# A change to a kernel

A Trainium2 kernel in Tile for eight cores. Each change is traced through the code before it is run; then its result is given, and at the end why.

## The inputs

From the reference program:

~~~python
kernel_name = 'mk_seq_postln_d1_jaxref_r4_92e410'
~~~

The reference program's inputs, by name, type and shape, before any split over the cores:

~~~text
L0_attn_inputs: bfloat16 [4, 2048, 256]
L0_attn_Wq: bfloat16 [256, 256]
L0_attn_bq: bfloat16 [256]
L0_attn_Wk: bfloat16 [256, 256]
L0_attn_bk: bfloat16 [256]
L0_attn_Wv: bfloat16 [256, 256]
L0_attn_bv: bfloat16 [256]
L0_attn_Wo: bfloat16 [256, 256]
L0_attn_bo: bfloat16 [256]
L0_ffn_w_gate: bfloat16 [704, 256]
L0_ffn_w_up: bfloat16 [704, 256]
L0_ffn_w_down: bfloat16 [256, 704]
~~~

## The kernel

This version passes the check below.

~~~python
import numpy as np
import ml_dtypes
import concourse.bass as bass
from concourse import mybir
from concourse.masks import make_identity
BF = mybir.dt.bfloat16
F32 = mybir.dt.float32
I32 = mybir.dt.int32
I16 = mybir.dt.int16
AF = mybir.ActivationFunctionType
OP = mybir.AluOpType
AX = mybir.AxisListType
D = 256
S = 2048
NH = 16
HD = 16
NF = 704
NKB = 16
QTOK = 1024
CHUNKS = [4, 2, 1, 1]
TIE = 1.0 + 2.0 ** -21
def input_shard_spec():
    return {"L0_attn_inputs": (("core_a", "core_b"), None, None)}
def _split3(v):
    hi = float(np.float32(ml_dtypes.bfloat16(v)))
    mid = float(np.float32(ml_dtypes.bfloat16(v - hi)))
    lo = float(np.float32(ml_dtypes.bfloat16(v - hi - mid)))
    return hi, mid, lo
def kernel(tc, ins, outs):
    nc = tc.nc
    x_d = ins["L0_attn_inputs"]
    out_d = outs[0]
    pid = nc.partition_id()
    half = pid % 2
    with tc.sbuf_pool(name="const", bufs=1) as cp, \
            tc.sbuf_pool(name="work", bufs=2) as wp, \
            tc.sbuf_pool(name="work1", bufs=1) as w1, \
            tc.sbuf_pool(name="pexp", bufs=3) as pp:
        ident = cp.tile([128, 128], BF, name="ident")
        make_identity(nc, ident[:])
        x_sb = cp.tile([128, 16, D], BF, name="x_sb")
        xr = x_d[0, :, :].rearrange("(t p) d -> p t d", p=128)
        w_raw = {nm: cp.tile([128, 2, D], BF, name="r" + nm) for nm in ("Wk", "Wq", "Wv", "Wo")}
        brow = cp.tile([1, 4, D], BF, name="brow")
        def ld_w(eng, nm):
            eng.dma_start(out=w_raw[nm][:], in_=ins["L0_attn_" + nm][:, :].rearrange("(k p) n -> p k n", p=128))
        def ld_x(eng, i):
            eng.dma_start(out=x_sb[:, 4 * i:4 * i + 4, :], in_=xr[:, 4 * i:4 * i + 4, :])
        ld_x(nc.sync, 0)
        ld_w(nc.scalar, "Wk")
        ld_x(nc.sync, 1)
        ld_w(nc.scalar, "Wq")
        ld_x(nc.sync, 2)
        ld_x(nc.scalar, 3)
        for i, nm in enumerate(("bq", "bk", "bv", "bo")):
            (nc.sync if i % 2 else nc.scalar).dma_start(out=brow[:, i, :], in_=ins["L0_attn_" + nm][:].rearrange("(o n) -> o n", o=1))
        ld_w(nc.sync, "Wv")
        ld_w(nc.sync, "Wo")
        xres = cp.tile([128, 8, D], BF, name="xres")
        nc.sync.dma_start(out=xres[:], in_=x_d[0, bass.ds(half * QTOK, QTOK), :].rearrange("(t p) d -> p t d", p=128))
        wg_raw = cp.tile([128, 6, D], BF, name="wg_raw")
        wu_raw = cp.tile([128, 6, D], BF, name="wu_raw")
        wd_raw = cp.tile([128, 2, NF], BF, name="wd_raw")
        for t, nm in ((wg_raw, "L0_ffn_w_gate"), (wu_raw, "L0_ffn_w_up")):
            nc.sync.dma_start(out=t[:, 0:5, :], in_=ins[nm][0:640, :].rearrange("(t p) d -> p t d", p=128))
            nc.sync.dma_start(out=t[0:64, 5, :], in_=ins[nm][640:704, :])
        nc.sync.dma_start(out=wd_raw[:], in_=ins["L0_ffn_w_down"][:, :].rearrange("(t p) d -> p t d", p=128))
        U32 = mybir.dt.uint32
        pos = cp.tile([128, S], BF, name="pos")
        biasK = cp.tile([128, NH, 32], BF, name="biasK")
        biasQ = cp.tile([128, NH, 32], BF, name="biasQ")
        wkp = cp.tile([128, 2, NH, 32], BF, name="wkp")
        wqp = cp.tile([128, 2, NH, 32], BF, name="wqp")
        bvz = cp.tile([128, 2, D], BF, name="bvz")
        ones1 = cp.tile([128, 128], BF, name="ones1")
        zer = cp.tile([128, 512], BF, name="zer")
        vA = cp.tile([128, NKB, NH, 32], BF, name="vA")
        two = cp.tile([1, 8], I32, name="two")
        nc.vector.memset(pos[:], 0.0)
        nc.vector.memset(wkp[:], 0.0)
        nc.vector.memset(pos[0:1, :].bitcast(U32), 0x3F803F80)
        nc.vector.memset(biasK[:], 0.0)
        nc.vector.memset(biasK[32:33, :, 16:19], 1.0)
        nc.vector.memset(biasK[64:65, :, 19:22], 1.0)
        nc.vector.memset(wqp[:], 0.0)
        nc.vector.memset(biasQ[:], 0.0)
        nc.gpsimd.iota(two[:], [[-1, 8]], base=127, channel_multiplier=0)
        nc.gpsimd.iota(pos[32:33, :], [[128, 16], [0, 128]], base=-1920, channel_multiplier=0,
                       allow_small_or_imprecise_dtypes=True)
        nc.gpsimd.iota(pos[64:65, :], [[0, 16], [1, 128]], base=-127, channel_multiplier=0,
                       allow_small_or_imprecise_dtypes=True)
        nc.gpsimd.memset(ones1[:], 0.0)
        nc.gpsimd.memset(ones1[0:1, :], 1.0)
        nc.gpsimd.memset(bvz[:], 0.0)
        nc.gpsimd.memset(zer[:], 0.0)
        nc.gpsimd.memset(vA[:, :, :, 16:32], 0.0)
        nc.gpsimd.memset(vA[:, :, :, 16], 1.0)
        nc.vector.tensor_scalar(two[:], two[:], 23, None, OP.logical_shift_left)
        p2b = two[:].bitcast(F32).unsqueeze(2).to_broadcast([1, 8, 2])
        bq_v = biasQ[0:1].rearrange("p (m e) j -> p m e j", e=2)
        for j, c in enumerate(_split3(2.0 ** -0.5)):
            nc.vector.tensor_scalar(bq_v[:, :, 0, 16 + j:20 + j:3], p2b, c, None, OP.mult)
        nc.vector.tensor_scalar(bq_v[:, :, 1, 16:20:3], p2b, 0.5, None, OP.mult)
        hv = lambda ap: ap.rearrange("p (h d) -> p h d", d=HD)
        for k in range(2):
            nc.vector.tensor_copy(wkp[:, k, :, 0:16], hv(w_raw["Wk"][:, k, :]))
        for k in range(2):
            nc.vector.tensor_scalar(wqp[:, k, :, 0:16], hv(w_raw["Wq"][:, k, :]), 0.25, None, OP.mult)
        nc.vector.tensor_scalar(biasQ[0:1, :, 0:16], hv(brow[:, 0, :]), 0.25, None, OP.mult)
        nc.vector.tensor_copy(biasK[0:1, :, 0:16], hv(brow[:, 1, :]))
        nc.vector.tensor_copy(bvz[0:1, :, :], brow[:, 2:4, :])
        xT = cp.tile([128, 2, S], BF, name="xT")
        kT = cp.tile([128, 4, S], BF, name="kT")
        qT = cp.tile([128, 4, QTOK], BF, name="qT")
        def evac(i, out, in_):
            if i % 2 == 0:
                nc.vector.tensor_copy(out, in_)
            else:
                nc.scalar.copy(out, in_)
        ofs = nc.tensor.partition_id() % 2 * QTOK
        def k_unit(pool, Q, n, ei, tag):
            ps = pool.tile([128, 512], F32, name="kps", tag=tag)
            lw = wkp[:].rearrange("p k (q h) j -> p k q (h j)", q=4)
            lb = biasK[:].rearrange("p (q h) j -> p q (h j)", q=4)
            for k in range(2):
                nc.tensor.matmul(ps[:], lw[:, k, Q, :], xT[:, k, 512 * n:512 * n + 512], start=(k == 0), stop=False)
            nc.tensor.matmul(ps[:], lb[:, Q, :], pos[:, 512 * n:512 * n + 512], start=False, stop=True)
            evac(ei, kT[:, Q, 512 * n:512 * n + 512], ps[:])
        def q_unit(pool, Q, n, ei, tag):
            ps = pool.tile([128, 512], F32, name="qps", tag=tag)
            lw = wqp[:].rearrange("p k (q h) j -> p k q (h j)", q=4)
            lb = biasQ[:].rearrange("p (q h) j -> p q (h j)", q=4)
            for k in range(2):
                nc.tensor.matmul(ps[:], lw[:, k, Q, :], xT[:, k, bass.ds(ofs + 512 * n, 512)], start=(k == 0), stop=False)
            nc.tensor.matmul(ps[:], lb[:, Q, :], pos[:, 0:512], start=False, stop=True)
            evac(ei, qT[:, Q, 512 * n:512 * n + 512], ps[:])
        def v_unit(pool, n, ei, tag):
            ps = pool.tile([128, 2, D], F32, name="vps", tag=tag)
            for j in range(2):
                kb = 2 * n + j
                for k in range(2):
                    nc.tensor.matmul(ps[:, j, :], xT[:, k, 128 * kb:128 * kb + 128], w_raw["Wv"][:, k, :], start=(k == 0), stop=False)
                nc.tensor.matmul(ps[:, j, :], ones1[:], bvz[:, 0, :], start=False, stop=True)
            evac(ei, vA[:, 2 * n:2 * n + 2, :, 0:16], ps[:].rearrange("p t (h d) -> p t h d", d=HD))
        with tc.psum_pool(name="pro", bufs=8) as pro:
            for n in range(4):
                tp = pro.tile([128, 2, 512], BF, name="tp", tag="pro")
                for k in range(2):
                    for t in range(4):
                        nc.tensor.transpose(tp[:, k, 128 * t:128 * t + 128], x_sb[:, 4 * n + t, 128 * k:128 * k + 128], ident[:])
                evac(n, xT[:, :, 512 * n:512 * n + 512], tp[:])
                if n == 0:
                    k_unit(pro, 0, 0, 1, "pro")
            q_unit(pro, 0, 0, 0, "pro")
            k_unit(pro, 0, 1, 1, "pro")
        def quant(src, dst, F, exact, np_=128):
            G = F // 16
            dt, it = (F32, I32) if exact else (BF, I16)
            v3 = lambda ap: ap.rearrange("p (g e) -> p g e", e=16)
            am = wp.tile([128, 88], F32, name="am", tag="am")
            rc = wp.tile([128, 88], F32, name="rc", tag="rc")
            one, half_ = F * 1.04 + 65, F * 0.52 + 65
            fast = half_ if exact else F * 0.26 + 65
            yield ("d", one)
            nc.vector.tensor_reduce(am[0:np_, 0:G], v3(src), AX.X, OP.max, apply_absolute_value=True)
            yield ("d", 100)
            nc.vector.tensor_scalar(am[0:np_, 0:G], am[0:np_, 0:G], TIE / 6.0, TIE * 1e-12, OP.mult, OP.max)
            yield ("d", 100 + 6 * G)
            nc.vector.reciprocal(rc[0:np_, 0:G], am[0:np_, 0:G])
            bc = lambda t: t[0:np_, 0:G].unsqueeze(2).to_broadcast([np_, G, 16])
            if exact:
                xn = w1.tile([128, NF], dt, name="xn", tag="xnf")
                cc = w1.tile([128, NF], dt, name="cc", tag="ccf")
            else:
                xn = wp.tile([128, 2 * NF], dt, name="xn", tag="xnb")
                cc = wp.tile([128, 2 * NF], dt, name="cc", tag="ccb")
            xa, ca = xn[0:np_, 0:F], cc[0:np_, 0:F]
            yield ("d", one)
            nc.vector.tensor_tensor(v3(xa), v3(src), bc(rc), OP.mult)
            yield ("d", fast)
            nc.vector.tensor_scalar(ca.bitcast(it), xa.bitcast(it), 0x7F800000 if exact else 0x7F80, None, OP.bitwise_and)
            yield ("d", fast)
            nc.vector.tensor_scalar(ca, ca, 1.0, 1.5 * 2.0 ** 22 if exact else 96.0, OP.max, OP.mult)
            yield ("d", one if exact else half_)
            nc.vector.tensor_tensor(xa, xa, ca, OP.add)
            yield ("d", one if exact else half_)
            nc.vector.tensor_tensor(xa, xa, ca, OP.subtract)
            yield ("d", one)
            nc.vector.tensor_tensor(v3(dst), v3(xa), bc(am), OP.mult)
        wgT = cp.tile([128, 2, NF], BF, name="wgT")
        wuT = cp.tile([128, 2, NF], BF, name="wuT")
        wdT = cp.tile([128, 6, D], BF, name="wdT")
        l_all = cp.tile([128, 128], F32, name="l_all")
        res = cp.tile([128, 8, D], BF, name="res")
        out_v = out_d[:, :, :].rearrange("b s d -> (b s) d").rearrange("(r t p) d -> p r t d", p=128, t=8)
        STEP = 1120.0
        class Thread:
            def __init__(self, gen, now):
                self.gen, self.wake, self.req, self.dve, self.live = gen, now, None, None, True
        class Sched:
            LIM = 900.0
            def __init__(self):
                self.now = 0
                self.dve = 0.0
                self.free = [0, 0]
                self.threads = []
                self.last = None
                self.left = 0
                self.drain = False
            def cost(self, ns):
                self.dve = max(self.dve, self.now * STEP + 300) + ns
            def done_in(self):
                return max(1, int(np.ceil((self.dve + 300 - self.now * STEP) / STEP)))
            def release(self, *tags):
                for t in tags:
                    self.free[int(t[1])] = self.now + (0 if self.drain else self.done_in())
            def spawn(self, gen, front=False):
                th = Thread(gen, self.now)
                if front:
                    self.threads.insert(0, th)
                else:
                    self.threads.append(th)
            def turn(self, th):
                send = None
                if th.dve is not None:
                    if self.dve - self.now * STEP > self.LIM and not self.drain:
                        return False
                    self.cost(th.dve + (0 if self.last is not th else 125))
                    self.last = th
                else:
                    if th.wake > self.now and not self.drain:
                        return False
                    if th.req is not None and th.req[0]:
                        nb, pe = th.req
                        got = [i for i in range(2) if self.free[i] <= self.now][:nb]
                        if len(got) < nb or pe > self.left:
                            return False
                        self.left -= pe
                        for i in got:
                            self.free[i] = 10 ** 9
                        send = [f"m{i}" for i in got]
                try:
                    nxt = th.gen.send(send)
                except StopIteration:
                    th.live = False
                    return True
                if nxt[0] == "d":
                    th.dve, th.req = nxt[1], None
                else:
                    th.dve, th.req, th.wake = None, (nxt[1], nxt[3]), self.now + nxt[0]
                return True
            def step(self, budget):
                self.left = budget
                moved = True
                while moved:
                    moved = False
                    for th in list(self.threads):
                        if th.live and self.turn(th):
                            moved = True
                            if self.drain and th.req is not None and not th.req[0]:
                                pass
                    self.threads = [t for t in self.threads if t.live]
                    if self.drain:
                        break
                self.now += 1
        sc = Sched()
        with tc.psum_pool(name="sps", bufs=1, reuse_waits="tile") as sps, \
                tc.psum_pool(name="pvp", bufs=1, reuse_waits="tile") as pvp, \
                tc.psum_pool(name="mps", bufs=1, reuse_waits="tile") as mps, \
                tc.manual_schedule(engines={mybir.EngineType.PE, mybir.EngineType.Activation}):
            def proj():
                items = []
                for n in range(8):
                    items.append((3 * n - 4, lambda tg, n=n: v_unit(mps, n, 0, tg)))
                items.append((4, lambda tg: k_unit(mps, 0, 2, 0, tg)))
                items.append((10, lambda tg: k_unit(mps, 0, 3, 0, tg)))
                for Q in range(1, 4):
                    g0 = 25 * Q - 11
                    items.append((g0, lambda tg, Q=Q: q_unit(mps, Q, 0, 0, tg)))
                    for n in range(4):
                        items.append((g0 + 1 + 5 * n, lambda tg, Q=Q, n=n: k_unit(mps, Q, n, 0, tg)))
                for Q in range(4):
                    items.append((76 + 2 * Q, lambda tg, Q=Q: q_unit(mps, Q, 1, 0, tg)))
                items.sort(key=lambda a: a[0])
                for g, f in items:
                    (tg,) = yield (max(0, g - sc.now), 1, 1, 700)
                    f(tg)
                    sc.cost(620)
                    sc.release(tg)
            def weights():
                yield (16, 0, 0, 0)
                for raw, dst in ((wg_raw, wgT), (wu_raw, wuT)):
                    for i in range(3):
                        parts = ((2 * i, 2, 128),) if i < 2 else ((4, 1, 128), (5, 1, 64))
                        for t0, n, np_ in parts:
                            qd = wp.tile([128, 2, D], BF, name="wq8", tag="wq8")
                            yield from quant(raw[0:np_, t0:t0 + n, :].rearrange("p t d -> p (t d)"),
                                             qd[0:np_, 0:n, :].rearrange("p t d -> p (t d)"), n * D, True, np_)
                            (tg,) = yield (sc.done_in(), 1, 1, 400)
                            tp = mps.tile([128, 2, 2, 128], BF, name="wtp", tag=tg)
                            for t in range(n):
                                for k in range(2):
                                    nc.tensor.transpose(tp[:, k, t, 0:np_], qd[0:np_, t, 128 * k:128 * k + 128], ident[0:np_, 0:np_])
                            w = 128 * (n - 1) + np_
                            nc.vector.tensor_copy(dst[:, :, 128 * t0:128 * t0 + w],
                                                  tp[:].rearrange("p k t c -> p k (t c)")[:, :, 0:w])
                            sc.cost(600)
                            sc.release(tg)
                            yield (1, 0, 0, 0)
                for t in range(2):
                    qd = w1.tile([128, NF], BF, name="wq9", tag="wq9")
                    yield from quant(wd_raw[:, t, :], qd[:], NF, True)
                    (tg,) = yield (sc.done_in(), 1, 1, 500)
                    tp = mps.tile([128, 6, 128], BF, name="wtp2", tag=tg)
                    for k in range(6):
                        c = 128 if k < 5 else 64
                        nc.tensor.transpose(tp[0:c, k, :], qd[:, 128 * k:128 * k + c], ident[:])
                    nc.vector.tensor_copy(wdT[:, 0:5, 128 * t:128 * t + 128], tp[:, 0:5, :])
                    nc.vector.tensor_copy(wdT[0:64, 5, 128 * t:128 * t + 128], tp[0:64, 5, :])
                    sc.cost(900)
                    sc.release(tg)
                    yield (1, 0, 0, 0)
            ctx_tiles = {}
            fin = {}
            def finalize(qt0, nq, Q, cu):
                ctx = ctx_tiles[qt0]
                (tg,) = yield (sc.done_in(), 1, 1, 350)
                tp = mps.tile([128, nq, 4, 32], BF, name="ftp", tag=tg)
                for t in range(nq):
                    nc.tensor.transpose(tp[:, t].rearrange("p g d -> p (g d)"), cu[:, 128 * t:128 * t + 128], ident[:])
                ls = l_all[:, 16 * qt0 + Q * 4 * nq:16 * qt0 + (Q + 1) * 4 * nq].rearrange("p (t g) -> p t g", g=4)
                nc.vector.tensor_copy(ls, tp[:, :, :, 16])
                rl = wp.tile([128, 4, 4], F32, name="rl", tag="rl")
                nc.vector.reciprocal(rl[:, 0:nq], ls)
                nc.vector.tensor_tensor(ctx[:, :, 64 * Q:64 * Q + 64].rearrange("p t (g d) -> p t g d", d=16),
                                        tp[:, :, :, 0:16], rl[:, 0:nq].unsqueeze(3).to_broadcast([128, nq, 4, 16]), OP.mult)
                sc.cost(500 + 75 * nq)
                sc.release(tg)
                fin[qt0] += 1
            def attention(qt0, nq):
                W = 128 * nq
                kpb = 512 // W
                ctx_tiles[qt0] = cp.tile([128, nq, D], BF, name="ctx", tag=f"ctx{qt0}")
                fin[qt0] = 0
                banks = [(Q, jb, g) for Q in range(4) for jb in range(NKB // kpb) for g in range(4)]
                groups = []
                i = 0
                while i < len(banks):
                    n = 3 if len(groups) % 2 == 0 else 2
                    groups.append(banks[i:i + n])
                    i += n
                pend = []
                cur = {}
                def pv_bank(bank, P, s):
                    Q, jb, g = bank
                    if Q not in cur:
                        cur[Q] = pvp.tile([128, W], F32, name="pv", tag="pv")
                    pv = cur[Q]
                    for j in range(kpb):
                        kb = jb * kpb + j
                        nc.tensor.matmul(pv[32 * g:32 * g + 32, :], vA[:, kb, 4 * Q + g, :], P[:, s, j * W:(j + 1) * W],
                                         start=(kb == 0), stop=(kb == NKB - 1), skip_group_check=True)
                    if jb == NKB // kpb - 1 and g == 3:
                        cu = wp.tile([128, 512], BF, name="cu", tag="cu")
                        nc.vector.tensor_copy(cu[:, 0:W], pv[:])
                        sc.cost(W * 1.05 + 200)
                        sc.spawn(finalize(qt0, nq, Q, cu), front=True)
                        return True
                    return False
                def warm(b):
                    g = b[0][2]
                    nc.tensor.matmul(cur[b[0][0]][32 * g:32 * g + 32, :], zer[:, 0:32], zer[:, 0:W],
                                     start=False, stop=False, skip_group_check=True)
                for gi, grp in enumerate(groups):
                    sz = 3 if gi % 2 == 0 else 2
                    sp = sps.tile([128, sz, 512], F32, name="sp", tag=f"s{sz}")
                    for s, (Q, jb, g) in enumerate(grp):
                        for j in range(kpb):
                            kb = jb * kpb + j
                            nc.tensor.matmul(sp[:, s, j * W:(j + 1) * W], kT[32 * g:32 * g + 32, Q, 128 * kb:128 * kb + 128],
                                             qT[32 * g:32 * g + 32, Q, 128 * qt0:128 * qt0 + W], start=True, stop=True)
                    P = pp.tile([128, sz, 512], BF, name="P", tag=f"P{sz}")
                    n = len(grp)
                    nc.scalar.activation(P[:, 0:n, :], sp[:, 0:n, :], AF.Exp)
                    if gi % 2 == 0 and gi > 0:
                        stop = False
                        while pend and pend[0][3] <= gi - 2 and not stop:
                            b = pend.pop(0)
                            stop = pv_bank(*b[:3])
                        if not stop and b[0][0] in cur:
                            warm(b)
                    sc.step(1100 if gi % 2 == 1 else 400)
                    pend += [(b, P, s, gi) for s, b in enumerate(grp)]
                for a in pend:
                    pv_bank(*a[:3])
            def rsqrt(var, out, n):
                a = wp.tile([128, 4], F32, name="nwa", tag="nwa")
                b = wp.tile([128, 4], F32, name="nwb", tag="nwb")
                a, b = a[:, 0:n], b[:, 0:n]
                yield ("d", 70)
                nc.vector.tensor_scalar(a, var, 1e-5, None, OP.add)
                yield ("d", 70)
                nc.vector.tensor_scalar(b.bitcast(I32), a.bitcast(I32), 1, None, OP.logical_shift_right)
                yield ("d", 70)
                nc.vector.tensor_scalar(out.bitcast(I32), b.bitcast(I32), -1.0, float(0x5F3759DF), OP.mult, OP.add)
                for _ in range(3):
                    yield ("d", 70)
                    nc.vector.tensor_tensor(b, out, out, OP.mult)
                    yield ("d", 70)
                    nc.vector.scalar_tensor_tensor(b, b, -0.5, a, OP.mult, OP.mult)
                    yield ("d", 70)
                    nc.vector.scalar_tensor_tensor(out, b, 1.5, out, OP.add, OP.mult)
            def ln_stats(mv, t, src):
                st = wp.tile([128, 6], F32, name="st", tag="st")
                yield ("d", 335)
                nc.vector.bn_stats(st[:], src)
                yield ("d", 75)
                nc.vector.bn_aggr(mv[:, t, :], st[:])
            def ln_apply(mv, src, dst, n):
                rs = wp.tile([128, 2], F32, name="rs", tag="rs")
                yield from rsqrt(mv[:, 0:n, 1], rs[:, 0:n], n)
                for t in range(n):
                    yield ("d", 200)
                    nc.vector.tensor_scalar(dst[t], src[t], mv[:, t, 0:1], rs[:, t:t + 1], OP.subtract, OP.mult)
            active = [0]
            def unit(qt0, nq, t0, n):
                while active[0] >= 2:
                    yield (1, 0, 0, 0)
                active[0] += 1
                ctx = ctx_tiles[qt0]
                fl = lambda a: a.rearrange("p t d -> p (t d)")
                xs = wp.tile([128, 2, D], F32, name="xs", tag="xs")
                x1 = wp.tile([128, 2, D], F32, name="x1", tag="x1")
                ys = wp.tile([128, 2, D], F32, name="ys", tag="ys")
                mv = wp.tile([128, 2, 2], F32, name="mv", tag="mv")
                mv2 = wp.tile([128, 2, 2], F32, name="mv2", tag="mv2")
                (tg,) = yield (sc.done_in(), 1, 1, 120 * n + 110)
                tp = mps.tile([128, 2, 2, 128], BF, name="ctp", tag=tg)
                for t in range(n):
                    for k in range(2):
                        nc.tensor.transpose(tp[:, t, k, :], ctx[:, t0 + t, 128 * k:128 * k + 128], ident[:])
                cT = wp.tile([128, 2, 2, 128], BF, name="cT", tag="cT")
                nc.vector.tensor_copy(cT[:, 0:n], tp[:, 0:n])
                sc.cost(300 * n)
                sc.release(tg)
                (tg,) = yield (sc.done_in(), 1, 1, 330 * n + 100)
                ps = mps.tile([128, 2, D], F32, name="ops", tag=tg)
                for t in range(n):
                    for k in range(2):
                        nc.tensor.matmul(ps[:, t], cT[:, t, k, :], w_raw["Wo"][:, k, :], start=(k == 0), stop=False)
                    nc.tensor.matmul(ps[:, t], ones1[:], bvz[:, 1, :], start=False, stop=True)
                nc.vector.tensor_tensor(xs[:, 0:n], ps[:, 0:n], xres[:, qt0 + t0:qt0 + t0 + n, :], OP.add)
                sc.cost(300 * n + 150)
                sc.release(tg)
                for t in range(n):
                    yield from ln_stats(mv, t, xs[:, t, :])
                yield from ln_apply(mv, [xs[:, t, :] for t in range(n)], [x1[:, t, :] for t in range(n)], n)
                xq = wp.tile([128, 2, D], BF, name="xq", tag="xq")
                yield from quant(fl(x1[:, 0:n]), fl(xq[:, 0:n]), n * D, False)
                (tg,) = yield (sc.done_in(), 1, 1, 120 * n + 110)
                tp = mps.tile([128, 2, 2, 128], BF, name="xtp", tag=tg)
                for t in range(n):
                    for k in range(2):
                        nc.tensor.transpose(tp[:, t, k, :], xq[:, t, 128 * k:128 * k + 128], ident[:])
                xqT = wp.tile([128, 2, 2, 128], BF, name="xqT", tag="xqT")
                nc.vector.tensor_copy(xqT[:, 0:n], tp[:, 0:n])
                sc.cost(300 * n)
                sc.release(tg)
                hh = wp.tile([128, 2, NF], BF, name="hh", tag="hh")
                d = sc.done_in()
                for t in range(n):
                    for c in range(2):
                        ta, tb = yield (d, 2, 3, 700)
                        d = 1
                        cs = slice(352 * c, 352 * c + 352)
                        gp = mps.tile([128, 352], F32, name="gp", tag=ta)
                        up = mps.tile([128, 352], F32, name="up", tag=tb)
                        for k in range(2):
                            nc.tensor.matmul(gp[:], xqT[:, t, k, :], wgT[:, k, cs], start=(k == 0), stop=(k == 1))
                        for k in range(2):
                            nc.tensor.matmul(up[:], xqT[:, t, k, :], wuT[:, k, cs], start=(k == 0), stop=(k == 1))
                        th = wp.tile([128, 352], F32, name="th", tag="th")
                        nc.scalar.activation(th[:], gp[:], AF.Tanh, scale=0.5)
                        yield (1, 0, 0, 0)
                        sg = wp.tile([128, 352], F32, name="sg", tag="sg")
                        nc.vector.scalar_tensor_tensor(sg[:], th[:], 1.0, gp[:], OP.add, OP.mult)
                        nc.vector.scalar_tensor_tensor(hh[:, t, cs], sg[:], 0.5, up[:], OP.mult, OP.mult)
                        sc.cost(1100)
                        sc.release(ta, tb)
                hq = wp.tile([128, 2, NF], BF, name="hq", tag="hq")
                yield from quant(fl(hh[:, 0:n]), fl(hq[:, 0:n]), n * NF, False)
                d = sc.done_in()
                hT = wp.tile([128, 2, 6, 128], BF, name="hT", tag="hT")
                for t in range(n):
                    (tg,) = yield (d, 1, 1, 450)
                    d = 1
                    tp = mps.tile([128, 6, 128], BF, name="htp", tag=tg)
                    for k in range(6):
                        c = 128 if k < 5 else 64
                        nc.tensor.transpose(tp[0:c, k, :], hq[:, t, 128 * k:128 * k + c], ident[:])
                    nc.vector.tensor_copy(hT[:, t, 0:5, :], tp[:, 0:5, :])
                    nc.vector.tensor_copy(hT[0:64, t, 5, :], tp[0:64, 5, :])
                    sc.cost(700)
                    sc.release(tg)
                d = sc.done_in()
                for t in range(n):
                    (tg,) = yield (d, 1, 1, 700)
                    d = 1
                    ps = mps.tile([128, D], F32, name="dps", tag=tg)
                    for k in range(6):
                        c = 128 if k < 5 else 64
                        nc.tensor.matmul(ps[:], hT[0:c, t, k, :], wdT[0:c, k, :], start=(k == 0), stop=(k == 5))
                    nc.vector.tensor_tensor(ys[:, t, :], ps[:], x1[:, t, :], OP.add)
                    sc.cost(450)
                    sc.release(tg)
                    yield from ln_stats(mv2, t, ys[:, t, :])
                yield from ln_apply(mv2, [ys[:, t, :] for t in range(n)], [res[:, qt0 + t0 + t, :] for t in range(n)], n)
                active[0] -= 1
                send(qt0 + t0, n)
            def post(qt0, nq):
                while fin[qt0] < 4:
                    yield (1, 0, 0, 0)
                for t0 in range(0, nq, 2):
                    sc.spawn(unit(qt0, nq, t0, min(2, nq - t0)))
            def send(qt0, nq):
                ev = wp.tile([128, 8, 2 * D], BF, name="ev", tag="ev")[:, :, 0:nq * D]
                mine = res[:, qt0:qt0 + nq, :].rearrange("p t d -> p (t d)")
                with tc.collective(replica_groups=[list(range(8))], shared_outs=[ev], sems=1) as cc:
                    (recv,) = cc.sems
                    inc = cc.remote_dma_broadcast_einops(ev, mine, remote_sem=recv, repeat="R p f -> S p R f")
                    cc.wait_inc(recv, inc, acquire=[ev])
                for t in range(nq):
                    nc.sync.dma_start(out=out_v[:, :, qt0 + t, :], in_=ev[:, :, t * D:(t + 1) * D])
            sc.spawn(proj())
            sc.spawn(weights())
            q0 = 0
            for ci, nq in enumerate(CHUNKS):
                attention(q0, nq)
                sc.spawn(post(q0, nq))
                q0 += nq
            sc.drain = True
            sc.free = [0, 0]
            while sc.threads:
                sc.step(10 ** 6)
~~~

## The check

Each version is built for the chip and then run in the instruction-level simulator with its race detector on. The run must end, and the outputs must be finite and agree with the reference within bounds. A version can fail by a data race, a semaphore race, a deadlock, NaN or inf, wrong values, a read of memory that it has not written, or a refusal by the build. The simulator fills memory that was never written with NaN and refuses most reads of bytes that still belong to an earlier tile. Tile gives a tile its slot at its first write; tiles of one tag take their slots in the order in which the code first writes them, while other ready work may be reordered; a deadlock over slots is found when the kernel is built.

## Change 1, to the kernel above

~~~diff
--- before.py
+++ after.py
@@ -194,6 +194,7 @@
         res = cp.tile([128, 8, D], BF, name="res")
         out_v = out_d[:, :, :].rearrange("b s d -> (b s) d").rearrange("(r t p) d -> p r t d", p=128, t=8)
         STEP = 1120.0
+        FILL = 640
         class Thread:
             def __init__(self, gen, now):
                 self.gen, self.wake, self.req, self.dve, self.live = gen, now, None, None, True
@@ -360,6 +361,8 @@
                         kb = jb * kpb + j
                         nc.tensor.matmul(pv[32 * g:32 * g + 32, :], vA[:, kb, 4 * Q + g, :], P[:, s, j * W:(j + 1) * W],
                                          start=(kb == 0), stop=(kb == NKB - 1), skip_group_check=True)
+                    if g == 3:
+                        state[Q] = True
                     if jb == NKB // kpb - 1 and g == 3:
                         cu = wp.tile([128, 512], BF, name="cu", tag="cu")
                         nc.vector.tensor_copy(cu[:, 0:W], pv[:])
@@ -367,10 +370,13 @@
                         sc.spawn(finalize(qt0, nq, Q, cu), front=True)
                         return True
                     return False
-                def warm(b):
-                    g = b[0][2]
-                    nc.tensor.matmul(cur[b[0][0]][32 * g:32 * g + 32, :], zer[:, 0:32], zer[:, 0:W],
-                                     start=False, stop=False, skip_group_check=True)
+                def warm(used):
+                    if not cur or state["closed"] or not state.get(max(cur)):
+                        return
+                    pv = cur[max(cur)]
+                    for _ in range(int((FILL - used) / (110 + 0.2 * W) + 0.5)):
+                        nc.tensor.matmul(pv[:], zer[:, 0:128], zer[:, 0:W], start=False, stop=False, skip_group_check=True)
+                state = {"closed": True}
                 for gi, grp in enumerate(groups):
                     sz = 3 if gi % 2 == 0 else 2
                     sp = sps.tile([128, sz, 512], F32, name="sp", tag=f"s{sz}")
@@ -387,9 +393,10 @@
                         while pend and pend[0][3] <= gi - 2 and not stop:
                             b = pend.pop(0)
                             stop = pv_bank(*b[:3])
-                        if not stop and b[0][0] in cur:
-                            warm(b)
+                        state["closed"] = stop
                     sc.step(1100 if gi % 2 == 1 else 400)
+                    if gi % 2 == 1:
+                        warm(1100 - sc.left)
                     pend += [(b, P, s, gi) for s, b in enumerate(grp)]
                 for a in pend:
                     pv_bank(*a[:3])
~~~

### Trace

1. The hunks in order.
 - `FILL = 640` is a new Python number; it touches no memory.
 - In `pv_bank`, `if g == 3: state[Q] = True` is a Python flag, set after the bank's matmuls are written.
 - `warm(used)` replaces `warm(b)`. It writes zero matmuls into `pv[:]`, all 128 partitions by W columns of tag "pv" in pool `pvp`, from `zer[:, 0:128]` and `zer[:, 0:W]`.
 - `state = {"closed": True}` is created once per `attention` call.
 - At even gi > 0, `state["closed"] = stop` replaces the old call of `warm`. At odd gi, `warm(1100 - sc.left)` runs after `sc.step`.

2. Names. `state` is assigned after `warm` and `pv_bank` are defined but before the group loop, and both are closures of `attention`, so every call finds it. `cur` holds only integer keys 0 to 3, so `max(cur)` is an integer. The string key "closed" lives in `state` and cannot collide with it. `sc.left` is set by `self.left = budget` at the head of `step` and lowered by `self.left -= pe`. At odd gi the budget is 1100, so `1100 - sc.left` is the work granted. The names resolve.

3. Repeat counts. With W = 512 the divisor is 110 + 102.4 = 212.4. Unused budget gives int(3.01 + 0.5) = 3 matmuls, used = 700 gives int(0.22) = 0, and used = 1100 gives int(-1.67) = -1, an empty range. With W = 256 the divisor is 161.2 and the largest count is int(4.47) = 4. With W = 128 it is 135.6 and the largest is int(5.22) = 5. All are legal arguments to `range`.

4. Operand legality. The stationary operand is [128, 128] bf16, the moving one [128, W] bf16 with W at most 512, and the output is [128, W] fp32, at most 2048 bytes, one bank. `zer` is [128, 512], filled whole by `nc.gpsimd.memset(zer[:], 0.0)`. The inner dimensions agree at K = 128. No NaN can come from `zer`, and no slice leaves its tile.

5. First trips, nq = 4, W = 512, kpb = 1. At gi = 0 nothing is popped. At gi = 1 `closed` is True and `cur` is empty, so `warm` returns. At gi = 2, entries with gi at most 0 are popped: banks 0, 1, 2, that is Q 0, jb 0, g 0 to 2. Then `closed` is False. Question: does the matmul at gi = 3 reach partitions 96 to 127 before any `start` there? `state.get(0)` is still None because g = 3 has not been popped, so `warm` returns. At gi = 4, groups 1 and 2 are popped, banks 3 to 7. Bank 3 is g = 3 and sets `state[0]`. A full-width zero matmul can come at gi = 5 at the earliest, and by then all four quadrants have had their kb = 0 matmul over all W columns. The flag closes this.

6. Written bits. Could a full-height matmul disturb four groups that share one bank? The Trainium skill's page on PSUM states that the bits are per quadrant and fp32 column, that only a first matmul clears them, and that a matmul without that flag adds where the bit is set. Here every bit of the W columns is set in all four quadrants, so 0.0 is added. A later pv matmul with `start=False` still finds its bits set and adds. For kpb = 2 and 4, `start=(kb == 0)` is true only for j = 0 of jb = 0, so no later `start` falls on a quadrant after `state[Q]` is set. The sums are preserved.

7. A middle boundary. Each even gi after 2 makes five more banks eligible, so the last popped are 2, 7, 12, ... up to 62. Bank 62 is Q 0, jb 15, g 2. There `stop` is False and `warm` is not held off by `closed` at the next odd gi, although quadrants 0 to 2 have had their `stop=True`. The same page says that last_mm has no observable effect, and the call carries `skip_group_check=True`. The evacuation has not been written yet, since it follows g = 3 of jb 15. At the next even gi bank 63 is popped, the copy to `cu` is written, `pv_bank` returns True, the loop ends, and `closed` becomes True. The following odd gi adds nothing.

8. Could a zero matmul hit the evacuated `pv` afterwards? At the even gi after that, `pend` holds banks 64 to 67 left over plus five more. The first pop creates `cur[1]`, so `max(cur)` is 1 and the old tile is out of reach. `closed` is now False, and bank 67 (g = 3) is among the nine popped, so `state[1]` is set. Had only g 0 to 2 been popped, `state.get(1)` would have been None. `pend` cannot be empty here, because group gi-2 is always eligible. The stale-tile suspicion closes on `max(cur)` together with `closed`.

9. Short chunks. For nq = 1 there are 16 banks per Q and 64 in all. Last popped indices are 2, 7, 12, then banks 13 to 15 with a stop at 15. Leftovers 16 and 17 are joined by five more, and bank 19 sets `state[1]` in that same pass. At most one Q can close per pass, since the loop ends at the first stop. The tail `for a in pend: pv_bank(*a[:3])` calls no `warm`. `cur` and `state` are new in each call, so no flag leaks from one chunk to the next.

10. Neighbours on the tensor engine. Before the zero matmuls come those written in `sc.step` (into `mps`) and the score matmuls (into `sps`); after them come the next group's scores. Score matmuls use 32-row tiles but write `sps` banks, not the `pv` bank. In the `pv` bank both kinds of write contract over all 128 rows, so they are not from different row tiles, and the tensor engine page says that matmuls complete in program order. The only other engine on the `pv` bank is VectorE, through the copy to `cu`, written after every zero matmul of that Q; Tile tracks it as a read after write. No bank conflict is left.

11. Slots and waits. `pvp` has one slot. The zero matmuls access a tile that is already live and is not yet evacuated in code order, so they need no new slot. They wait on nothing later in the PE order, and the release of `pv` still follows the copy. The removed `warm(b)` carried no wait that another line relied on. No cycle forms, and no semaphore of the broadcast in `send` is touched.

12. Weighing. The riskiest new access is the 128-partition zero matmul into an accumulating bank. It would spoil data if a quadrant were not started, and it would serve nothing if the tile were already evacuated. `state.get(max(cur))` closes the first case and `state["closed"] = stop` the second. What is added is exact zero from initialised memory. The forecast is that the version passes.

Verdict before the run: it passes the check (chance of passing: 92 in 100).

### Result

The version passed the check.

## Why change 1 passed

A near version read memory that it had not written, or went out of bounds:

~~~text
concourse.bass_interp.WorkerFailure: Worker process crashed during simulation: 1 (exit code 1), 2 (exit code 1), 3 (exit code 1), 4 (exit code 1), 5 (exit code 1), 6 (exit code 1), 7 (exit code 1), 8 (exit code 1)
Worker 1 raised RuntimeError: Attempt to read data for psum tensor pv_1548 (id: 159) accessed memory that's potentially conflicting with
- pv_1236 (line 358, id: 126)
(The other workers' errors are in this exception's `raised`, and on stderr.)
~~~

From that version to this one:

~~~diff
--- before.py
+++ after.py
@@ -362,4 +362,6 @@
                         nc.tensor.matmul(pv[32 * g:32 * g + 32, :], vA[:, kb, 4 * Q + g, :], P[:, s, j * W:(j + 1) * W],
                                          start=(kb == 0), stop=(kb == NKB - 1), skip_group_check=True)
+                    if g == 3:
+                        state[Q] = True
                     if jb == NKB // kpb - 1 and g == 3:
                         cu = wp.tile([128, 512], BF, name="cu", tag="cu")
@@ -370,5 +372,5 @@
                     return False
                 def warm(used):
-                    if not cur or state["closed"]:
+                    if not cur or state["closed"] or not state.get(max(cur)):
                         return
                     pv = cur[max(cur)]
~~~

The weakest place is `gi` = 3, the second odd `gi` of each `attention` call; at `gi` = 1 `cur` is empty and `closed` is True. At `gi` = 2 only banks 0, 1 and 2 of Q 0 are popped (g = 0, 1, 2), so `cur[0]` exists and `closed` is False, while partitions 96 to 127 have no matmul of this tile. A 128-partition matmul with `start=False` at `gi` = 3 would touch that quadrant. `not state.get(max(cur))` makes `warm` return, because `state[Q] = True` is set only after a g = 3 bank.

The near version lacked exactly these lines. It failed on a read of `pv_1548` that conflicted with `pv_1236`, a tile of the same name. The likely pair is Q 0 of a later `attention` call against Q 3 of the call before, since `pvp` has one buffer; the message does not name the partitions. At other Q boundaries bank g = 3 is popped in the same pass as the new tile's first bank.

The Trainium skill's PSUM page gives the rest of the rule: a matmul without the first flag adds where the written bit is set. The printed message shows the simulator treating such a matmul here as a read. Once all four quadrants have started, zeros are added and the sums stay. After evacuation `state["closed"] = stop` holds `warm` off until the next Q's tile exists.

On a chip. No chip run of this version is shown, and a pass in the simulator leaves that open.

The trace in hindsight. The forecast was right, and for the real cause. Step 5 decided it: at `gi` = 3 the flag is unset because bank 3 is popped only at `gi` = 4. Steps 7 to 9 close the evacuation side, and their counts of popped banks recompute correctly; in step 8 `pend` also holds banks 73 and 74, which are not yet eligible.

Step 6 has one false statement: "only a first matmul clears them". The PSUM page says a transpose of 1- or 2-byte elements also clears the bank's bits, whatever its flag. The conclusion stands, because the kernel's transposes during attention write `mps` tiles, not `pv`. Step 12 is wrong that an unstarted quadrant would have its data spoiled: the later `start=True` matmul of g = 3 overwrites whatever the zeros left there, and what the near version met was a refused read.

The pass settles for the simulator the doubt about unstarted quadrants and about a matmul into an evacuated tile. No step rested on left-out lines.

To carry over. When a filler matmul into an accumulating PSUM tile is widened from one quadrant to all 128 partitions, check at the first trip of every tile that each quadrant has already had its starting matmul, and that the filler stops once the tile is evacuated.
